# A change to a kernel

A Trainium2 kernel in raw Bass. Each change is traced through the code before it is run; then its result is given, and at the end why.

## The inputs

From the reference program:

~~~python
kernel_name = 'mk_seq_postln_d2_jaxref_r4_4c2688'
~~~

The reference program's inputs, by name, type and shape:

~~~text
L0_attn_x: float32 [2, 1024, 512]
L0_attn_Wk: float32 [512, 512]
L0_attn_Wv: float32 [512, 512]
L0_attn_Wr: float32 [512, 512]
L0_attn_Wo: float32 [512, 512]
L0_attn_time_decay: float32 [16, 32]
L0_attn_time_first: float32 [16, 32]
L0_ffn_SU_ug: float32 [512]
L0_ffn_SU_dp: float32 [2048]
L0_ffn_Wscale_ug: float32 [4096]
L0_ffn_Wscale_dp: float32 [512]
L0_ffn_W_up: float32 [2048, 512]
L0_ffn_W_gate: float32 [2048, 512]
L0_ffn_W_down: float32 [512, 2048]
L1_attn_qkv_w: float32 [1536, 512]
L1_attn_qkv_b: float32 [1536]
L1_attn_out_w: float32 [512, 512]
L1_attn_out_b: float32 [512]
L1_ffn_router_w: float32 [8, 512]
L1_ffn_shared_gate: float32 [352, 512]
L1_ffn_shared_up: float32 [352, 512]
L1_ffn_shared_down: float32 [512, 352]
L1_ffn_w_gate: float32 [8, 352, 512]
L1_ffn_w_up: float32 [8, 352, 512]
L1_ffn_w_down: float32 [8, 512, 352]
~~~

## The kernel

This version passes the check below. Parts that the changes do not touch are left out, as marked.

~~~python
import math
from contextlib import ExitStack
import numpy as np
import concourse.bass as bass
from concourse import mybir
ALU = mybir.AluOpType
ACT = mybir.ActivationFunctionType
AX = mybir.AxisListType
F32 = mybir.dt.float32
F32R = mybir.dt.float32r
BF16 = mybir.dt.bfloat16
U32 = mybir.dt.uint32
P = 128
C = 512
KT = C // P
TOKENS = 2048
BATCHES = 2
SEQ = TOKENS // BATCHES
TB = 512
NB = TOKENS // TB
TT = TB // P
# ... lines 22 to 24 left out
DMA = 16
def at_least(eng, sem, value):
    if isinstance(value, int) and value <= 0:
        return
    eng.wait_ge(sem, value)
def alone(eng):
    eng.nop(nofuse=True)
class Bench:
    def __init__(self, nc, tag):
        self.nc, self.tag, self.ctx, self.sems = nc, tag, ExitStack(), []
# ... lines 35 to 43 left out
    def next_at(self):
        return -(-self.nc.sbuf_base // ALIGN) * ALIGN
    def overlay(self, name, shape, offset, dt=F32):
        return self.nc.alloc_sbuf_tensor_at(self.tag + name, shape, dt, offset=offset)
    def psum(self, name, shape, dt=F32):
        return self.ctx.enter_context(self.nc.psum_tensor(self.tag + name, shape, dt))
    def sem(self, name):
        self.sems.append(self.nc.alloc_semaphore(self.tag + name))
        return self.sems[-1]
    def block(self):
        self.ctx.callback(self.clear)
        return self.ctx.enter_context(self.nc.Block())
# ... lines 56 to 58 left out
class Laid(Bench):
    def __init__(self, outer, tag):
        self.nc, self.tag, self.sems, self.at = outer.nc, tag, outer.sems, 0
    def sb(self, name, shape, dt=F32):
        size = int(np.prod(shape[1:])) * (2 if dt is BF16 else 4)
        t = self.overlay(name, shape, self.at, dt)
        self.at += -(-size // ALIGN) * ALIGN
        return t
    def next_at(self):
        return self.at
# ... lines 69 to 75 left out
class LayerNorm:
    def __init__(self, b, src, dst, slots=1, act_scales=False, res=None):
        self.slots, self.act_scales = slots, act_scales
        self.src, self.dst = (d.rearrange("(t p) c -> p t c", p=P) for d in (src, dst))
        self.res = res or b.sb("ln_res", [P, slots * TT, C])
        self.stats = b.sb("ln_stats", [P, TT, 6])
        self.mv = b.sb("ln_mv", [P, TT, 2])
        self.rstd = b.sb("ln_rstd", [P, TT])
        self.half = b.sb("ln_half", [P, TT])
        self.shift = b.sb("ln_shift", [P, TT])
        self.shift_ready = b.sem("ln_shift_ready")
        self.half_set = b.sem("ln_half_set")
        self.loaded = b.sem("ln_loaded")
        self.stored = b.sem("ln_stored")
        self.added = b.sem("ln_added")
        self.stats_taken = b.sem("ln_stats_taken")
        self.mv_taken = b.sem("ln_mv_taken")
        self.veps = b.sem("ln_veps")
        self.rooted = b.sem("ln_rooted")
# ... lines 95 to 100 stand in the diff
        at_least(eng, self.stored, (i - self.slots + 1) * DMA)
        if self.slots > 1 and not (isinstance(i, int) and i == 0):
# ... lines 103 to 108 stand in the diff
        if self.last(i):
            for t in range(TT):
                eng.wait_ge(self.scaled, i * TT + t + 1)
                eng.dma_start(self.dst[:, i * TT + t, :], self.tile(i, t)).then_inc(self.stored, DMA)
# ... lines 113 to 119 stand in the diff
        pool.memset(self.half[:, :], -0.5).then_inc(self.half_set, 1)
# ... lines 121 to 127 stand in the diff
        if self.act_scales:
            at_least(dve, self.shift_ready, i * 2)
        alone(dve)
        dve.bn_stats(self.stats[:, t, :], tile).then_inc(self.stats_taken, 1)
        dve.wait_ge(self.stats_taken, i * TT + t + 1)
        alone(dve)
        dve.bn_aggr(self.mv[:, t, :], self.stats[:, t, :]).then_inc(self.mv_taken, 1)
        if self.last(i) and t and not self.act_scales:
            self.scale_tile(dve, i, t - 1, t)
    def root(self, pool, i):
        if isinstance(i, int) and i == 0:
            pool.wait_ge(self.half_set, 1)
# ... lines 140 to 144 left out
    def root_tiles(self, pool, i, lo, hi, before):
# ... lines 146 to 153 left out
        if self.act_scales:
# ... lines 155 to 180 left out
def time_mix(nc, a, dst):
    PROJ = 3
    HIGHEST, LOWEST, MOST = math.exp(10.0), math.exp(-10.0), 1e11
    with Bench(nc, "tm_") as b:
# ... lines 185 to 212 left out
        ln = LayerNorm(b, a["x"], dst, slots=2, act_scales=True)
        w_dram = [a[n].rearrange("(k p) c -> p k c", p=P) for n in ("WkT", "WvT", "WrT", "WoT")]
        x_dram = a["xT"].rearrange("(k p) t -> p k t", p=P)
        block = b.block()
        @block.sync
        def _(sp):
            def load_x(i):
                at_least(sp, x_hi_ready, i)
                at_least(sp, x_lo_ready, i)
                sp.dma_start(raw_x[:, :, :], x_dram[:, :, bass.ds(i * TB, TB)]).then_inc(x_loaded, DMA)
# ... lines 223 to 236 left out
            ln.load(sp, 0)
            load_x(2)
            ln.load(sp, 1)
            with sp.Fori(3, NB) as i:
                load_x(i)
                ln.store(sp, i - 3)
                ln.load(sp, i - 1)
            ln.store(sp, NB - 3)
            ln.load(sp, NB - 1)
# ... lines 246 to 248 left out
        @block.gpsimd
# ... lines 250 to 275 left out
        @block.scalar
# ... lines 277 to 346 left out
        @block.tensor
# ... lines 348 to 390 left out
        @block.vector
        def _(dve):
# ... lines 393 to 404 left out
            def chain(i, m):
                s, j = i * KT + m, m % 2
                dve.wait_ge(clipped, s + 1)
                dve.tensor_tensor(wt[:, j, 0:1], wt[:, j, 0:1], first[:, m, bass.ds(i, 1)], ALU.mult)\
# ... lines 409 to 426 left out
                dve.tensor_scalar(den_carry[:, m:m + 1], den[:, j, TB - 1:TB], keep[:, bass.ds(i, 1)], None, ALU.mult)\
                    .then_inc(carry_set, 1)
                dve.wait_ge(num_ready, s + 1)
                dve.tensor_scalar(num_carry[:, m:m + 1], num[:, j, TB - 1:TB], keep[:, bass.ds(i, 1)], None, ALU.mult)\
# ... lines 431 to 477 left out
def earlier(i, per, n, slots=2):
    return i * per + (max(n - slots + 1, 0) if isinstance(n, int) else n - slots + 1)
def hadamard(n):
    h = np.ones((1, 1), np.int64)
    while h.shape[0] < n:
        h = np.block([[h, h], [h, -h]])
    return h
class Fold:
# ... lines 486 to 492 left out
    def __init__(self, b, nc, down, down_at, z, spare_at, banks, had_r):
        self.down_hi, self.down_lo = down
        self.rows, self.crossed = (b.overlay(n, [P, NCH, C], down_at + k * NCH * C * 4) for k, n in enumerate(("rows", "crossed")))
        spare = [b.overlay(f"spare{k}", [P, C], spare_at + k * C * 4, F32R) for k in range(2)]
        self.v_hi, self.v_lo = ([part[:, k, :] for k in range(KT)] + [more[:, :]] for part, more in zip(z, spare))
        self.scale = b.overlay("scale", [P, C], spare_at + 2 * C * 4)
        self.banks, self.had = banks, had_r
        self.had_high = b.sb("had_high", [P, P], F32R)
        self.same_low = b.sb("same_low", [P, self.HIGH])
        self.su_in, self.su = b.sb("su_dp_in", [P, NCH]), b.sb("su_dp", [P, NCH])
        self.scratch = nc.dram_tensor("down_rows", [FF, C], F32, kind="Internal").ap()
        self.raw_loaded = [b.sem(f"wd_loaded{k}") for k in range(4)]
        self.scale_loaded, self.su_loaded, self.su_ready = b.sem("scale_loaded"), b.sem("su_dp_loaded"), b.sem("su_dp_ready")
        self.low_ready, self.high_ready = b.sem("same_low_ready"), b.sem("had_high_ready")
        self.c_hi_ready, self.c_lo_ready, self.c_mixed, self.c_ready = (
            b.sem(n) for n in ("cross_hi_ready", "cross_lo_ready", "cross_mixed", "crossed_ready"))
        self.rows_stored = b.sem("down_rows_stored")
        self.rows_back = [b.sem(f"down_rows_back{k}") for k in range(PAIRS)]
        self.v_hi_ready, self.v_lo_ready, self.mixed = b.sem("v_hi_ready"), b.sem("v_lo_ready"), b.sem("fold_mixed")
        self.hi_ready, self.lo_ready = b.sem("down_hi_ready"), b.sem("down_lo_ready")
    def load(self, sp, a):
        n = NCH // 4
        for k in range(4):
            sp.dma_start(self.rows[:, k * n:(k + 1) * n, :], a["WdT"].rearrange("(q l) n -> q l n", l=NCH)[:, k * n:(k + 1) * n, :])\
                .then_inc(self.raw_loaded[k], DMA)
        sp.dma_start(self.su_in[:, :], a["SU_dp"]).then_inc(self.su_loaded, DMA)
# ... lines 519 to 525 left out
    def store_after(self, sp, n):
        for k, at in enumerate(self.STORE_AFTER):
            if at == n:
                self.store(sp, k)
    def bring_back_after(self, sp, n):
        for k, at in enumerate(self.BACK_AFTER):
            if at == n:
                sp.wait_ge(self.rows_stored, len(self.STORED) * DMA)
                sp.dma_start(self.rows[:, 2 * k:2 * k + 2, :], self.scratch.rearrange("(c p) n -> p c n", p=P)[:, 2 * k:2 * k + 2, :])\
# ... lines 535 to 548 left out
    def cross_high(self, act, g):
        for l in self.group(g):
            act.wait_ge(self.raw_loaded[l // 4], DMA)
            at_least(act, self.c_mixed, l - self.RING + 1)
            act.activation(self.v_hi[l % self.RING], self.rows[:, l, :], ACT.Copy).then_inc(self.c_hi_ready, 1)
    def cross_low(self, dve, g):
        for l in self.group(g):
            dve.wait_ge(self.c_hi_ready, l + 1)
            at_least(dve, self.c_mixed, l - self.RING + 1)
            dve.tensor_tensor(self.v_lo[l % self.RING], self.rows[:, l, :], f32(self.v_hi[l % self.RING]), ALU.subtract)\
# ... lines 559 to 576 left out
    def v_high(self, act, k):
        for c in self.pair(k):
            act.wait_ge(self.rows_back[k], DMA)
            at_least(act, self.mixed, c - KT + 1)
            act.activation(self.v_hi[c % KT], self.rows[:, c, :], ACT.Copy).then_inc(self.v_hi_ready, 1)
    def v_low(self, dve, k):
        for c in self.pair(k):
            at_least(dve, self.mixed, c - KT + 1)
            dve.wait_ge(self.v_hi_ready, c + 1)
            dve.tensor_tensor(self.v_lo[c % KT], self.rows[:, c, :], f32(self.v_hi[c % KT]), ALU.subtract)\
# ... lines 587 to 606 left out
def feed_forward(nc, a, src, dst, ident_in):
    with Bench(nc, "ff_") as b:
        down_at = b.next_at()
        down = b.pair("down", [P, NCH, C])
        turned_at = b.next_at()
        turned_in = b.sb("turned_in", [P, TT, C])
        z_hi, z_lo = b.pair("z", [P, KT, TB])
        x_at = b.next_at()
        x_hi, x_lo = b.pair("x", [P, KT, TB])
        fly = [b.overlay(f"fly{s}", [P, KT, TB], x_at + s * KT * TB * 4) for s in range(2)]
# ... lines 617 to 637 left out
        ln = LayerNorm(b, src, dst)
        fold = Fold(b, nc, down, down_at, (z_hi, z_lo), turned_at, aux, had_r[:, :])
        block = b.block()
        R = 2 * KT
        GATE, UP = 0, 1
        def chunks(eng, i, steps, end=PAIRS):
# ... lines 644 to 648 left out
            with eng.Fori(1, end) as q:
# ... lines 650 to 652 left out
        @block.sync
        def _(sp):
            def stage(i):
                at_least(sp, aux_done, i * R)
                sp.dma_start(turned_in[:, :, :], src.rearrange("(t p) c -> p t c", p=P)[:, bass.ds(i * TT, TT), :])\
                    .then_inc(staged, DMA)
            def first_block():
                chunk(0, 0, 0)
                chunk(0, 0, 1)
                fold.load(sp, a)
# ... lines 663 to 670 left out
                ln.load(sp, 0)
# ... lines 672 to 676 left out
            def block_steps(i, more):
# ... lines 678 to 684 left out
                ln.load(sp, i)
# ... lines 686 to 700 left out
        @block.gpsimd
# ... lines 702 to 720 left out
        @block.scalar
        def _(act):
# ... lines 723 to 735 left out
            def block_steps(i, more):
                def steps(q, n, ahead=True):
                    for j in range(2):
                        act.wait_ge(ug_done, (i * NCH + n + j) * 2 + 1)
                        at_least(act, h_lo_ready, i * NCH + n + j - 1)
                        act.activation(hf[:, j, :], gate[j][:, :], ACT.Silu,
                                       scale=sc[:, GATE, bass.ds(n + j, 1)]).then_inc(g_ready, 1)
# ... lines 743 to 747 left out
                        act.activation(h_hi[:, bass.ds(n + j, 1), :], hf[:, j:j + 1, :], ACT.Copy).then_inc(h_hi_ready, 1)
# ... lines 749 to 776 left out
        @block.tensor
# ... lines 778 to 861 left out
        @block.vector
        def _(dve):
# ... lines 864 to 866 left out
            def butterflies(i):
                assert KT == 4
                dve.wait_ge(signed, (i + 1) * KT)
                for lev in range(2):
                    src, dst = (fly[(lev + n) % 2][:, :, :].rearrange("p (g two e) n -> p g two e n", two=2, e=1 << lev)
                                for n in range(2))
                    for n, op in enumerate((ALU.add, ALU.subtract)):
                        dve.tensor_tensor(dst[:, :, n], src[:, :, 0], src[:, :, 1], op).then_inc(flown, 1)
# ... lines 875 to 887 left out
            def block_steps(i, more):
                def steps(q, n):
                    for j in range(2):
# ... lines 891 to 895 left out
                        dve.scalar_tensor_tensor(hf[:, j, :], up[j][:, :], sc[:, UP, bass.ds(n + j, 1)], hf[:, j, :],
# ... lines 897 to 901 left out
                        dve.tensor_tensor(h_lo[:, bass.ds(n + j, 1), :], hf[:, j:j + 1, :],
                                          f32(h_hi[:, bass.ds(n + j, 1), :]), ALU.subtract).then_inc(h_lo_ready, 1)
# ... lines 904 to 933 left out
HEADS, HD = 16, 32
HG = P // HD
UNITS = BATCHES * HEADS // HG
# ... lines 937 to 943 left out
class Maxima:
    def __init__(self, b, q_parts, k_parts, v_in):
        self.q_parts, self.k_parts, self.v_in = q_parts, k_parts, v_in
        self.qp, self.kp, self.vv, self.at = [], [], [], []
        for _ in range(SLOTS - 1):
            self.add_slot(b)
        self.loaded = [b.sem(f"loaded{s}") for s in range(SLOTS)]
        self.tops = b.sb("tops", [P, HG, QT])
        self.tops2 = b.sb("tops2", [P, HG, QT - TT])
        self.neg_hi, self.neg_lo = b.pair("neg", [HG * QT, P])
        self.ident, self.mask = b.sb("ident", [P, P]), b.sb("mask", [P, TB])
        self.bank = [b.psum(f"mx{s}", [P, TB]) for s in range(2)]
        self.small_loaded, self.open_set, self.ones_set = (b.sem(n) for n in ("small_loaded", "open_set", "ones_set"))
        self.piece_done, self.piece_read, self.tops_ready, self.tops_turned = (
            b.sem(n) for n in ("piece_done", "piece_read", "tops_ready", "tops_turned"))
        self.neg_hi_ready, self.neg_lo_ready = b.sem("neg_hi_ready"), b.sem("neg_lo_ready")
        self.rows_loaded = b.sem("rows_loaded")
    LOADS = 7
    def add_slot(self, b):
        n = len(self.qp)
        self.at.append(b.next_at())
# ... lines 965 to 970 left out
    def load_part(self, sp, u, n):
        j = u % SLOTS
        if n == self.LOADS - 1:
            dst, source = self.vv[j][:, :, :], self.v_in[u].rearrange("(t p) c -> p t c", p=P)
        else:
            stack, parts, order = ((self.qp, self.q_parts, (0, 1, 0)), (self.kp, self.k_parts, (0, 0, 1)))[n // 3]
            dst = f32(stack[j][(n % 3) * HD:(n % 3 + 1) * HD, :, :])
            source = parts[order[n % 3]][u * P:(u + 1) * P, :].rearrange("(h d) t -> d h t", h=HG)
        sp.dma_start(dst, source).then_inc(self.loaded[j], DMA)
    def load(self, sp, u):
        for n in range(self.LOADS):
            self.load_part(sp, u, n)
    def load_rows(self, sp, u):
        for n, (part, ready) in enumerate(((self.neg_hi, self.neg_hi_ready), (self.neg_lo, self.neg_lo_ready))):
# ... lines 985 to 987 left out
    def set_ones(self, eng, j):
        eng.memset(f32(self.kp[j][R_MAX:R_MAX + HD, :, :]), 1.0).then_inc(self.ones_set, 1)
# ... lines 990 to 992 left out
    def piece(self, pe, u, j, c, n):
        h, qt, lo, hi = PIECES[n]
        bank = self.bank[n % len(self.bank)]
        if n == 0:
            at_least(pe, self.neg_hi_ready, u)
            at_least(pe, self.neg_lo_ready, u)
            pe.wait_ge(self.loaded[j], (c + 1) * self.LOADS * DMA)
# ... lines 1000 to 1030 left out
def qkv(nc, a, src, q_parts, k_parts, v_out, mx):
# ... lines 1032 to 1034 left out
    with Bench(nc, "qkv_") as b:
# ... lines 1036 to 1043 left out
        whole = b.sb("whole", [P, 2, TB])
# ... lines 1045 to 1056 left out
        block = b.block()
        src_t = src.rearrange("(t p) c -> p t c", p=P)
        @block.sync
        def _(sp):
            def stage(i):
                at_least(sp, turned, i * KT)
                sp.dma_start(turned_in[:, :, :], src_t[:, bass.ds(i * TT, TT), :]).then_inc(staged, DMA)
# ... lines 1064 to 1074 left out
            def block_steps(i, more, unit_in=None):
                if more:
                    stage(i + 1)
                rows = (i // (NB // BATCHES)) * C
                cols = (i % (NB // BATCHES)) * TB
                for n in range(NQK):
                    j = n % 2
                    for part, ready, outs in ((part_hi, hi_ready, 0), (part_lo, lo_ready, 1)):
                        dst = (q_parts if n < KT else k_parts)[outs]
                        sp.wait_ge(ready, i * NQK + n + 1)
                        sp.dma_start(dst[bass.ds(rows + (n % KT) * P, P), bass.ds(cols, TB)], f32(part[:, j, :]))\
# ... lines 1086 to 1088 left out
                for t in range(TT):
                    sp.wait_ge(v_ready, i * TT + t + 1)
                    unit = (i // (NB // BATCHES)) * KT
                    sp.dma_start(v_out[bass.ds(unit, KT), bass.ds(cols + t * P, P), :].rearrange("g p c -> p g c"),
# ... lines 1093 to 1107 left out
        @block.gpsimd
# ... lines 1109 to 1123 left out
        @block.scalar
# ... lines 1125 to 1147 left out
        @block.tensor
# ... lines 1149 to 1205 left out
        @block.vector
        def _(dve):
# ... lines 1208 to 1223 left out
            def block_steps(i, more):
                cols = (i % (NB // BATCHES)) * TB
                for n in range(NQK):
# ... lines 1227 to 1230 left out
                    dve.scalar_tensor_tensor(whole[:, j, :], bank[j][:, :], bias[:, n:n + 1],
                                             rope[:, bass.ds(cols, TB)], ALU.add, ALU.mult).then_inc(whole_ready, 1)
# ... lines 1233 to 1247 left out
class OutWeights:
    def __init__(self, b):
        self.raw = b.sb("raw", [P, KT, C])
        self.weights_at = b.next_at()
        self.w = b.pair("w", [P, KT, C])
        self.bias = b.sb("bias", [P, C])
        self.loaded, self.bias_loaded = b.sem("loaded"), b.sem("bias_loaded")
        self.hi_ready, self.lo_ready = b.sem("hi_ready"), b.sem("lo_ready")
    def load(self, sp, a):
        sp.dma_start(self.raw[:, :, :], a["outT"].rearrange("(k p) c -> p k c", p=P)).then_inc(self.loaded, DMA)
        sp.dma_start(self.bias[:, :], a["out_bias"].partition_broadcast(P)).then_inc(self.bias_loaded, DMA)
    def high(self, act):
        act.wait_ge(self.loaded, DMA)
        act.activation(self.w[0][:, :, :], self.raw[:, :, :], ACT.Copy).then_inc(self.hi_ready, 1)
    def low(self, dve):
# ... lines 1263 to 1278 stand in the diff
        self.loaded = [b.sem(f"o_loaded{s}") for s in range(2)]
        self.hi_ready, self.lo_ready = b.sem("o_hi_ready"), b.sem("o_lo_ready")
        self.done, self.biased = b.sem("o_done"), b.sem("biased")
    def load(self, sp, i, pv_done):
        if i < 2:
            sp.wait_ge(pv_done, self.spare_free)
        else:
            sp.wait_ge(self.hi_ready, (i - 1) * KT)
            sp.wait_ge(self.lo_ready, (i - 1) * KT)
        sp.wait_ge(self.o_stored[i % 2], (i // 2 + 1) * (UNITS // BATCHES) * DMA)
        rows = (i // 2) * C
        sp.dma_start(self.raw[i % 2][:, :, :], self.o_in[rows:rows + C, (i % 2) * TB:(i % 2 + 1) * TB].rearrange("(k p) t -> p k t", p=P))\
            .then_inc(self.loaded[i % 2], DMA)
    def high(self, act, i, ks, pv_done):
        for k in ks:
            if k == 0:
                act.wait_ge(self.loaded[i % 2], (i // 2 + 1) * DMA)
                if i == 1:
                    act.wait_ge(pv_done, self.later_free)
                at_least(act, self.done, (i - 1) * TT)
            act.activation(self.hi[i % 2][:, k, :], self.raw[i % 2][:, k, :], ACT.Copy).then_inc(self.hi_ready, 1)
    def low(self, dve, i, ks):
        for k in ks:
            dve.wait_ge(self.hi_ready, i * KT + k + 1)
            at_least(dve, self.done, (i - 1) * TT)
            dve.tensor_tensor(self.lo[i % 2][:, k, :], self.raw[i % 2][:, k, :], f32(self.hi[i % 2][:, k, :]), ALU.subtract)\
                .then_inc(self.lo_ready, 1)
# ... lines 1306 to 1313 stand in the diff
        if i == 0:
            pe.wait_ge(self.ow.hi_ready, 1)
            pe.wait_ge(self.ow.lo_ready, 1)
            pe.wait_ge(self.mx.piece_read, UNITS * NP)
            pe.wait_ge(self.mx.neg_lo_ready, UNITS)
        for t in range(TT):
            at_least(pe, self.ln.added, (i - 1) * TT + t + 1)
            for k in range(KT):
                if t == 0:
                    pe.wait_ge(self.hi_ready, i * KT + k + 1)
                    pe.wait_ge(self.lo_ready, i * KT + k + 1)
                mm = product3(pe, self.bank[t][:, :], (self.hi[i % 2], self.lo[i % 2]), self.ow.w,
                              lambda u: u[:, k, t * P:(t + 1) * P], lambda u: u[:, k, :], k == 0, k == KT - 1)
# ... lines 1327 to 1338 left out
def attend(nc, a, src, dst, o_out, mx, ow, result):
    ROWS = R_MAX + 2
    QC = SEQ // TB
    STEPS = [(qc, j) for qc in range(QC) for j in range((qc + 1) * TT)]
    NS = len(STEPS)
    DIAGS = sum(j >= qc * TT for qc, j in STEPS)
    LAST_PIECES, TURN_STEP, FRONT = 8, 9, 12
    LAG = 2
    PT = LAG + 1
    ST = 3
    DIVIDE_CHUNKS = 4
    CHUNK = TB // DIVIDE_CHUNKS
    DIVIDE_LAST, DIVIDE_FIRST = 2, 7
    OW_STEP, SPLITS = 1, {6: [(0, (0, 1))], 7: [(0, (2, 3))], 8: [(1, (0, 1))], 9: [(1, (2, 3))]}
    assert NS % PT == 0 and NS * HG % ST == 0 and NP % 3 == 0 and QC == 2 and (UNITS - 2) % SLOTS == 0
# ... lines 1354 to 1359 stand in the diff
        st = [b.psum(f"st{s}", [P, TB]) for s in range(ST)]
        mx.bank.append(b.psum("mx2", [P, TB]))
        num, den = b.psum("num", [P, TB]), b.psum("den", [P, TB])
        ones_small_set = b.sem("ones_small_set")
        scores_done, exp_done, masked = b.sem("scores_done"), b.sem("exp_done"), b.sem("masked")
        pv_done, copied = b.sem("pv_done"), b.sem("copied")
        inverted, divided = b.sem("inverted"), b.sem("divided")
# ... lines 1367 to 1373 stand in the diff
        block = b.block()
        def diag(s):
            qc, j = STEPS[s]
            return (j - qc * TT) * P if j >= qc * TT else None
        def diags(s):
            return sum(diag(k) is not None for k in range(s))
        ENDS = [s for s in range(NS) if s == NS - 1 or STEPS[s + 1][0] != STEPS[s][0]]
        def pieces_at(u, s):
            if s <= LAST_PIECES:
                begin = FRONT if u else 0
                count = NP - begin
                lo, hi = (begin + count * n // (LAST_PIECES + 1) for n in (s, s + 1))
                return [(u + 1, n) for n in range(lo, hi)] if u + 1 < UNITS else []
            if s <= TURN_STEP or u + 2 >= UNITS:
                return []
            after = NS - 1 - TURN_STEP
            lo, hi = (FRONT * n // after for n in (s - TURN_STEP - 1, s - TURN_STEP))
            return [(u + 2, n) for n in range(lo, hi)]
        def place(g):
            return g // NS, g % NS
        @block.sync
        def _(sp):
            def store(u, qc):
                sp.wait_ge(divided, u * QC + qc + 1)
                sp.dma_start(o_out[u * P:(u + 1) * P, qc * TB:(qc + 1) * TB], num_sb[:, qc, :])\
                    .then_inc(o_stored[qc], DMA)
            ow.load(sp, a)
            for u in range(UNITS):
                if u + 2 < UNITS:
                    at_least(sp, pv_done, u * NS)
                    mx.load(sp, u + 2)
                if u == UNITS - 1:
                    out.load(sp, 0, pv_done)
                    out.load(sp, 1, pv_done)
                for n in range(PER_UNIT):
                    if u:
                        narrow.store(sp, (u - 1) * PER_UNIT + n)
                    narrow.load(sp, u * PER_UNIT + n)
                if u:
                    store(u - 1, 1)
                if u + 1 < UNITS:
                    mx.load_rows(sp, u + 1)
# ... lines 1416 to 1427 stand in the diff
            narrow.finish(sp)
            expert_sync(sp)
        @block.gpsimd
        def _(pool):
            pool.memset(ones[:, :], 1.0).then_inc(ones_small_set, 1)
            pool.wait_ge(ones_small_set, 1)
            mx.set_ones(pool, SLOTS - 1)
            pool.wait_ge(mx.ones_set, SLOTS)
            for u in range(UNITS):
                for s in range(NS):
                    if s == TT:
                        for n in range(PER_UNIT):
# ... lines 1440 to 1442 left out
                    pool.wait_ge(exp_done, (u * NS + s + 1) * HG)
# ... lines 1444 to 1448 left out
        @block.scalar
        def _(act):
            def copy_out(u, qc):
                act.wait_ge(pv_done, u * NS + ENDS[qc] + 1)
                at_least(act, o_stored[qc], u * DMA)
                act.activation(den_sb[:, qc, :], den[:, :], ACT.Copy).then_inc(copied, 1)
                act.activation(num_sb[:, qc, :], num[:, :], ACT.Copy).then_inc(copied, 1)
            def exps(u, s):
                off = diag(s) or 0
                at_least(act, pv_done, u * NS + s - LAG)
                for h in range(HG):
                    act.wait_ge(scores_done, (u * NS + s) * HG + h + 1)
                    act.activation(pt[:, s % PT, h, off:TB], st[(s * HG + h) % ST][:, off:TB], ACT.Exp,
                                   scale=SCALE).then_inc(exp_done, 1)
            for g in range(UNITS * NS):
                u, s = place(g)
                exps(u, s)
                if g >= LAG and place(g - LAG)[1] in ENDS:
                    ended, at = place(g - LAG)
                    copy_out(ended, ENDS.index(at))
                if s == TURN_STEP and u + 1 < UNITS:
                    mx.negate_high(act, u + 1)
                if u == UNITS - 1:
                    if s == OW_STEP:
                        ow.high(act)
                    for i, ks in SPLITS.get(s, ()):
                        out.high(act, i, ks, pv_done)
            copy_out(UNITS - 1, QC - 1)
            out.high(act, 2, range(KT), pv_done)
            out.scale(act, 0)
            out.high(act, 3, range(KT), pv_done)
            out.scale(act, 1)
            expert_scalar(act)
        @block.tensor
        def _(pe):
            def scores(u, s):
# ... lines 1485 to 1488 left out
                for h in range(HG):
                    at_least(pe, exp_done, (u * NS + s) * HG + h + 1 - ST)
                    pe.matmul(st[(s * HG + h) % ST][:, off:TB], kp[j][0:ROWS, h, kt * P:(kt + 1) * P],
# ... lines 1492 to 1495 left out
            def pv(u, s):
                qc, kt = STEPS[s]
                off = diag(s) or 0
                pe.wait_ge(exp_done, (u * NS + s + 1) * HG)
# ... lines 1500 to 1504 left out
                for total, lhs in ((num, None), (den, ones)):
                    for h in range(HG):
                        rows = slice(h * HD, (h + 1) * HD)
                        mm = pe.matmul(total[rows, off:TB], vv[u % SLOTS][:, kt, rows] if lhs is None else lhs[:, :],
                                       pt[:, s % PT, h, off:TB], start=first, stop=last, skip_group_check=True)
                mm.then_inc(pv_done, 1)
            pe.wait_ge(ones_small_set, 1)
            for g in range(UNITS * NS):
# ... lines 1513 to 1519 left out
                if s == TURN_STEP and u + 1 < UNITS:
                    mx.turn(pe, u + 1)
            for g in range(UNITS * NS - LAG, UNITS * NS):
# ... lines 1523 to 1526 left out
        @block.vector
        def _(dve):
# ... lines 1529 to 1535 left out
            for g in range(UNITS * NS):
# ... lines 1537 to 1539 left out
                if s == LAST_PIECES and u + 1 < UNITS:
                    mx.join(dve, u + 1)
                if s == TURN_STEP and u + 1 < UNITS:
# ... lines 1543 to 1545 left out
                if u == UNITS - 1:
                    if s == OW_STEP:
                        ow.low(dve)
# ... lines 1549 to 1552 left out
            for chunk in range(DIVIDE_CHUNKS):
                invert(UNITS - 1, 1, chunk)
# ... lines 1555 to 1560 left out
def attention(nc, a, src, dst, result):
    def scratch(name, shape, dt=F32):
        return nc.dram_tensor(name, shape, dt, kind="Internal").ap()
    q_parts = [scratch(f"q_{n}", [UNITS * P, SEQ]) for n in ("hi", "lo")]
    k_parts = [scratch(f"k_{n}", [UNITS * P, SEQ]) for n in ("hi", "lo")]
    v = scratch("v_tokens", [UNITS, SEQ, P])
    o = scratch("attended", [UNITS * P, SEQ])
    with Bench(nc, "mx_") as b:
        b.ctx.callback(b.clear)
        mx = Maxima(b, q_parts, k_parts, v)
        qkv(nc, a, src, q_parts, k_parts, v, mx)
        with Bench(nc, "ow_") as c:
            c.ctx.callback(c.clear)
            ow = OutWeights(c)
            attend(nc, a, src, dst, o, mx, ow, result)
EXPERTS = 8
INNER = 352
MC = [min(P, INNER - c) for c in range(0, INNER, P)]
NM = len(MC)
LAST = MC[-1]
TOPK = 2
ENTRIES = NT * TOPK
TILES = ENTRIES + EXPERTS - 1
class NarrowWeights:
    BUFFERS = 3
    def __init__(self, nc, b, a):
        self.pieces = [(e, g) for e in range(EXPERTS) for g in range(3)]
        self.gu = nc.dram_tensor("expert_gu_bf", [EXPERTS, P, 2, KT * INNER], BF16, kind="Internal").ap()
        self.d = nc.dram_tensor("expert_d_bf", [EXPERTS, P, NM * C], BF16, kind="Internal").ap()
        self.a = a
        self.raw = [b.sb(f"raw{s}", [P, NM * C]) for s in range(self.BUFFERS)]
        self.cast = [b.sb(f"cast{s}", [P, NM * C], BF16) for s in range(self.BUFFERS)]
        self.loaded = [b.sem(f"loaded{s}") for s in range(self.BUFFERS)]
        self.stored = [b.sem(f"stored{s}") for s in range(self.BUFFERS)]
        self.narrowed = b.sem("narrowed")
    def cols(self, n):
        return KT * INNER if self.pieces[n][1] < 2 else NM * C
    def load(self, sp, n):
        e, g = self.pieces[n]
        sp.wait_ge(self.narrowed, n - self.BUFFERS + 1) if n >= self.BUFFERS else None
        source = self.a["expert_gu"][e][:, g].rearrange("p k n -> p (k n)") if g < 2 \
            else self.a["expert_d"][e].rearrange("p m n -> p (m n)")
        sp.dma_start(self.raw[n % self.BUFFERS][:, 0:self.cols(n)], source).then_inc(self.loaded[n % self.BUFFERS], DMA)
    def narrow(self, pool, n):
        s = n % self.BUFFERS
        pool.wait_ge(self.loaded[s], (n // self.BUFFERS + 1) * DMA)
        at_least(pool, self.stored[s], (n // self.BUFFERS) * DMA)
        pool.tensor_copy(self.cast[s][:, 0:self.cols(n)], self.raw[s][:, 0:self.cols(n)]).then_inc(self.narrowed, 1)
    def store(self, sp, n):
# ... lines 1610 to 1612 left out
        sp.dma_start(self.gu[e][:, g] if g < 2 else self.d[e], self.cast[s][:, 0:self.cols(n)]).then_inc(self.stored[s], DMA)
    def finish(self, sp):
        for s in range(self.BUFFERS):
            sp.wait_ge(self.stored[s], len(range(s, len(self.pieces), self.BUFFERS)) * DMA)
def experts(b, a, src, dst, narrow, mx, ow, out, banks, freed):
# ... lines 1618 to 1622 left out
    rows_x = b.nc.dram_tensor("expert_rows", [ENTRIES * P, C], BF16, kind="Internal").ap()
    rows_y = b.nc.dram_tensor("expert_out", [(ENTRIES + TILES) * P, C], BF16, kind="Internal").ap()
    b.at = mx.at[0] + 2 * KT * TB * 4 + KT * TB * 8
    gu_at = b.next_at()
# ... lines 1627 to 1629 left out
    x_at = b.next_at()
# ... lines 1631 to 1633 left out
    assert b.at <= ow.weights_at
    b.at = ow.weights_at
    e_at = b.next_at()
# ... lines 1637 to 1639 left out
    y_in = b.overlay("y_in", [P, NT, TOPK, C], e_at, BF16)
    assert b.at <= mx.at[2] + 2 * HG * SEQ * 4
    b.at = mx.at[2] + 2 * HG * SEQ * 4
    in_at = b.next_at()
    turned_in = b.sb("turned_in", [P, TT, C])
    sh = b.sb("sh_whole", [P, 2, TB])
    sh_at = b.next_at()
    sh_hi, sh_lo = b.pair("sh", [P, SHB, NM, TB])
    raw_d = b.overlay("raw_d", [P, NM, C], b.next_at() - NM * C * 4)
    raw_at = b.next_at()
    raw_gu = b.overlay("raw_gu", [P, 2, KT, INNER], raw_at)
    raw_router = b.overlay("raw_router", [P, KT, EXPERTS], raw_at + 2 * KT * INNER * 4)
    diag = b.sb("diag", [P, NT, TOPK, P], BF16)
    spot_at = b.next_at()
# ... lines 1654 to 1662 left out
    small_at = b.next_at()
    b.at = mx.at[0]
    e_d = b.sb("e_d", [P, EXPERTS, NM, C], BF16)
    res_at = [b.next_at(), x_at, x_at + KT * TB * 4, in_at]
    res = [b.sb("res0", [P, TT, C])] + [b.overlay(f"res{i}", [P, TT, C], res_at[i]) for i in range(1, NB)]
    res_lo = [b.overlay(f"res_lo{i}", [P, TT, C], at, F32R) for i, at in enumerate(res_at)]
    assert b.at <= gu_at
# ... lines 1670 to 1673 left out
    res_hi = [b.overlay(f"res_hi{t}", [P, C], at, F32R) for t, at in enumerate(homes)]
    b.at = small_at
    late = [gu_at]
    def later(name, shape, dt=F32):
        t = b.overlay(name, shape, late[0], dt)
        late[0] += -(-int(np.prod(shape[1:])) * (4 if dt is F32 else 2) // ALIGN) * ALIGN
        return t
    where = later("where", [P, ENTRIES, TILES], BF16)
    sent = later("sent", [P, ENTRIES, 2, TILES], BF16)
    over = later("over", [P, EXPERTS, ENTRIES])
    own_first = later("own_first", [P, TOPK, NT, EXPERTS])
    passed = later("passed", [P, TILES, EXPERTS])
    late[0] = gu_at
    x_row = [later(f"x_row{s}", [P, C], BF16) for s in range(RING)]
    x_t = [later(f"x_t{s}", [P, KT, P], BF16) for s in range(2)]
    sig = [later(f"sig{s}", [P, INNER]) for s in range(2)]
    he = [later(f"he{s}", [P, NM * P], BF16) for s in range(2)]
    he_t = [later(f"he_t{s}", [P, NM, P], BF16) for s in range(2)]
    y_row = [later(f"y_row{s}", [P, C], BF16) for s in range(YRING)]
# ... lines 1693 to 1701 left out
    before = b.sb("before", [P, NT + 1, EXPERTS], BF16)
# ... lines 1703 to 1713 left out
    assert b.at <= 229344
# ... lines 1715 to 1742 left out
        b.sem(n) for n in ("he_ready", "he_t_done", "he_t_ready", "down_done", "y_ready"))
# ... lines 1744 to 1747 left out
    stats_taken, mv_taken, rooted, inverted, shift_ready, scaled, stored = (
        b.sem(n) for n in ("stats_taken", "mv_taken", "rooted", "inverted", "shift_ready", "scaled", "stored"))
    src_t, dst_t = (d.rearrange("(t p) c -> p t c", p=P) for d in (src, dst))
# ... lines 1751 to 1755 left out
    ROOTS = [(n, n + 2) for n in range(0, NT - 2, 2)] + [(NT - 2, NT - 1), (NT - 1, NT)]
    def roots_before(n):
        return 1 + next(r for r, (lo, hi) in enumerate(ROOTS) if lo <= n < hi)
    def chunk_done(eng, c):
        i, pos = c // NM, c % NM
        if pos == NM - 1:
            eng.wait_ge(x_free, (i + 1) * KT)
        else:
            eng.wait_ge(gu_done, i * (NM - 1) + pos + 1)
# ... lines 1765 to 1770 left out
    def on_sync(sp):
# ... lines 1772 to 1776 left out
        def load_expert(e):
            sp.dma_start(e_gu[:, e, :, :, :].rearrange("p g k n -> p (g k n)"), narrow.gu[e].rearrange("p g n -> p (g n)"))\
                .then_inc(e_loaded, DMA)
            sp.dma_start(e_d[:, e, :, :].rearrange("p m n -> p (m n)"), narrow.d[e]).then_inc(e_loaded, DMA)
        def rows(i):
            sp.wait_ge(x_bf_ready, i + 1)
            for k in range(TOPK):
                at = rows_x[i * TT * TOPK * P:(i + 1) * TT * TOPK * P, :].rearrange("(t k p) c -> k p t c", k=TOPK, p=P)
                sp.dma_start(at[k], x_bf[:, :, :]).then_inc(rows_stored, DMA)
        sp.wait_ge(ow.hi_ready, 1)
        sp.wait_ge(ow.lo_ready, 1)
        sp.dma_start(ident[:, :], a["ident"]).then_inc(small_loaded, DMA)
# ... lines 1789 to 1800 stand in the diff
        stage(1)
        out.ln.finish(sp)
        sp.dma_start(res[0][:, :, :], src_t[:, 0:TT, :]).then_inc(res_loaded[0], DMA)
        for i in range(1, NB):
            load_expert(2 * i - 2)
            load_expert(2 * i - 1)
            rows(i)
            if i < NB - 1:
                stage(i + 1)
        load_expert(EXPERTS - 2)
        load_expert(EXPERTS - 1)
        sp.wait_ge(x_free, NB * KT)
        for i in range(1, NB):
            if i == NB - 1:
                sp.wait_ge(x_bf_ready, NB)
            sp.dma_start(res[i][:, :, :], src_t[:, i * TT:(i + 1) * TT, :]).then_inc(res_loaded[i], DMA)
# ... lines 1817 to 1824 left out
        for n, t in enumerate(FINAL):
            sp.wait_ge(scaled, n + 1)
            sp.dma_start(dst_t[:, t, :], res[t // TT][:, t % TT, :]).then_inc(stored, DMA)
        sp.wait_ge(stored, NT * DMA)
    def on_gpsimd(pool):
# ... lines 1830 to 1856 left out
        def fetch(q):
            if q >= RING:
                pool.wait_ge(x_t_done, q - RING + 1)
            pool.indirect_dma_start(x_row[q % RING][:, :], None, rows_x[:, :],
                                    bass.IndirectOffsetOnAxis(ap=row_from[:, q:q + 1], axis=0))\
                .then_inc(x_row_in[q % RING], DMA)
        def send(q):
            pool.wait_ge(y_ready, q + 1)
            pool.indirect_dma_start(rows_y[:, :], bass.IndirectOffsetOnAxis(ap=row_to[:, q:q + 1], axis=0),
# ... lines 1866 to 1875 left out
    def on_scalar(act):
# ... lines 1877 to 1880 left out
                act.activation(x_hi[:, k, :], aux[k % 2][:, :], ACT.Copy).then_inc(x_hi_ready, 1)
        def shared(i, pos):
            c, m = i * NM + pos, ORDER[pos]
            rows, s = MC[m], c % 2
            chunk_done(act, c)
            at_least(act, sh_hi_ready, c - 1)
            at_least(act, sh_lo_ready, c - 1)
            act.activation(sh[0:rows, s, :], gate[s][0:rows, :], ACT.Sigmoid).then_inc(sig_ready, 1)
            if pos == 0:
                at_least(act, logits_turned, i)
                act.activation(logits_t[LAST:LAST + EXPERTS, :], gate[s][LAST:LAST + EXPERTS, :], ACT.Copy)\
                    .then_inc(logits_ready, 1)
            act.wait_ge(sh_ready, c + 1)
            if i >= SHB:
                act.wait_ge(sd_done, (i - SHB + 1) * TT)
            act.activation(sh_hi[0:rows, i % SHB, m, :], sh[0:rows, s, :], ACT.Copy).then_inc(sh_hi_ready, 1)
        def take_y(q):
            act.wait_ge(down_done, q + 1)
            at_least(act, y_out[q % YRING], (q // YRING) * DMA)
            act.activation(y_row[q % YRING][:, :], dn[q % 2][:, :], ACT.Copy).then_inc(y_ready, 1)
        def res_high(t):
            if t == 0:
                act.wait_ge(sd_taken, len(EARLY_DOWN))
            if t == LATE_TILES[0]:
                act.wait_ge(res_loaded[NB - 1], DMA)
                act.wait_ge(sent_done, 1)
            act.activation(res_hi[t][:, :], res[t // TT][:, t % TT, :], ACT.Copy, scale=2.0 if t in LATE_TILES else 1.0)\
                .then_inc(res_hi_ready, 1)
        act.wait_ge(raw_loaded, DMA)
        act.activation(sg_hi[:, :, 0:INNER], raw_gu[:, 0], ACT.Copy).then_inc(sw_hi, 1)
# ... lines 1911 to 1939 left out
        def scale(r):
            lo, hi = ROOTS[r]
            act.wait_ge(shift_ready, r + 1)
            for n in range(lo, hi):
                row = res[FINAL[n] // TT][:, FINAL[n] % TT, :]
                act.activation(row, final_bank[n % BANKS][:, :], ACT.Identity, bias=shift[:, n:n + 1], scale=rstd[:, n:n + 1]).then_inc(scaled, 1)
        for r, (lo, hi) in enumerate(ROOTS):
# ... lines 1947 to 1951 left out
    def on_tensor(pe):
# ... lines 1953 to 1963 left out
        def shared_gu(i, pos, between):
            c, m = i * NM + pos, ORDER[pos]
            rows, s = MC[m], c % 2
            g_rows = rows + (EXPERTS if m == NM - 1 else 0)
# ... lines 1968 to 1974 left out
            for k in range(KT):
# ... lines 1976 to 1984 left out
                mm = product3(pe, up[s][0:rows, :], (su_hi, su_lo), (x_hi, x_lo),
                              lambda u: u[:, k, m * P:m * P + rows], lambda u: u[:, k, :], k == 0, k == KT - 1)
# ... lines 1987 to 2008 left out
        def shared_down(i, t, bank, last):
            pe.wait_ge(sh_hi_ready, (i + 1) * NM)
            pe.wait_ge(sh_lo_ready, (i + 1) * NM)
            for m, rows in enumerate(MC):
                mm = product3(pe, bank[:, :], (sh_hi, sh_lo), (sd_hi, sd_lo),
                              lambda u: u[0:rows, i % SHB, m, t * P:(t + 1) * P], lambda u: u[0:rows, m, :],
# ... lines 2015 to 2037 left out
        pe.wait_ge(freed, UNITS * 2 * 2)
# ... lines 2039 to 2104 left out
        def down(q, e):
            pe.wait_ge(he_t_ready, q + 1)
            at_least(pe, y_ready, q - 1)
            for m, rows in enumerate(MC):
                mm = pe.matmul(dn[q % 2][:, :], he_t[q % 2][0:rows, m, :], e_d[0:rows, e, m, :],
# ... lines 2110 to 2137 left out
        for n, t in enumerate(LATE_TILES):
# ... lines 2139 to 2144 left out
        for n, t in enumerate(FINAL):
# ... lines 2146 to 2153 left out
    def on_vector(dve):
# ... lines 2155 to 2159 left out
        def shared(i, pos):
            c, m = i * NM + pos, ORDER[pos]
            rows, s = MC[m], c % 2
            dve.wait_ge(sig_ready, c + 1)
            dve.tensor_tensor(sh[0:rows, s, :], up[s][0:rows, :], sh[0:rows, s, :], ALU.mult).then_inc(sh_ready, 1)
            dve.wait_ge(sh_ready, c + 1)
            dve.wait_ge(sh_hi_ready, c + 1)
            dve.tensor_tensor(sh_lo[0:rows, i % SHB, m, :], sh[0:rows, s, :], f32(sh_hi[0:rows, i % SHB, m, :]), ALU.subtract)\
# ... lines 2168 to 2293 left out
        def take_down(n):
# ... lines 2295 to 2298 left out
            row = res[i][:, t, :]
# ... lines 2300 to 2369 left out
        def res_low(t):
            low, whole = (r[t // TT][:, t % TT, :] for r in (res_lo, res))
# ... lines 2372 to 2394 left out
        def invert(r):
            at = slice(*ROOTS[r])
            dve.wait_ge(rooted, r + 1)
            dve.reciprocal(rstd[:, at], root[:, at]).then_inc(inverted, 1)
            dve.wait_ge(inverted, r + 1)
            dve.scalar_tensor_tensor(shift[:, at], mv[:, at, 0], -1.0, rstd[:, at], ALU.mult, ALU.mult).then_inc(shift_ready, 1)
        for n, t in enumerate(FINAL):
# ... lines 2402 to 2405 left out
            for r, (lo, hi) in enumerate(ROOTS):
# ... lines 2407 to 2421 left out
def outer_weights(down):
    rows = np.zeros((NM * P, C), down.dtype)
    rows[:INNER] = down.T
    return rows.reshape(NM, P, C).transpose(1, 0, 2)
# ... lines 2426 to 2430 left out
def lay_out(d):
# ... lines 2432 to 2435 left out
    at = np.arange(P)
    return {
# ... lines 2438 to 2451 left out
        "causal": np.where(at[None, :] > at[:, None], -1e30, 0.0).astype(np.float32),
# ... lines 2453 to 2473 left out
~~~

## The check

Each version is built for the chip and then run in the instruction-level simulator with its race detector on. The run must end, and the outputs must be finite and agree with the reference within bounds. A version can fail by a data race, a semaphore race, a deadlock, NaN or inf, wrong values, a read of memory that it has not written, or a refusal by the build. The simulator fills memory that was never written with NaN and refuses most reads of bytes that still belong to an earlier tile.

## Change 1, to the kernel above

~~~diff
--- before.py
+++ after.py
@@ -95,6 +95,8 @@
         self.scaled = b.sem("ln_scaled")
     def rows(self, i, t=0, count=1):
         return bass.ds((i % self.slots) * TT + t if self.slots > 1 else t, count)
+    def block(self, i):
+        return self.res[:, self.rows(i, 0, TT), :]
     def tile(self, i, t):
         return self.res[:, self.rows(i, t), :].rearrange("p o c -> p (o c)")
     def load(self, eng, i):
@@ -103,6 +105,8 @@
             eng.wait_ge(self.added, (i - 1) * TT + 1)
         alone(eng)
         eng.dma_start(self.res[:, self.rows(i, 0, TT), :], self.src[:, bass.ds(i * TT, TT), :]).then_inc(self.loaded, DMA)
+    def wait_loaded(self, eng, i):
+        eng.wait_ge(self.loaded, (i + 1) * DMA)
     def last(self, i):
         return isinstance(i, int) and i == NB - 1
     def store(self, eng, i):
@@ -113,7 +117,7 @@
             return
         eng.wait_ge(self.scaled, (i + 1) * TT)
         alone(eng)
-        eng.dma_start(self.dst[:, bass.ds(i * TT, TT), :], self.res[:, self.rows(i, 0, TT), :]).then_inc(self.stored, DMA)
+        eng.dma_start(self.dst[:, bass.ds(i * TT, TT), :], self.block(i)).then_inc(self.stored, DMA)
     def finish(self, eng):
         eng.wait_ge(self.stored, (NB - 1 + TT) * DMA)
     def prepare(self, pool):
@@ -121,7 +125,7 @@
     def add(self, dve, i, t, term):
         tile = self.tile(i, t)
         if t == 0:
-            dve.wait_ge(self.loaded, (i + 1) * DMA)
+            self.wait_loaded(dve, i)
         dve.tensor_tensor(tile, term, tile, ALU.add).then_inc(self.added, 1)
         dve.wait_ge(self.added, i * TT + t + 1)
         at_least(dve, self.rooted, i)
@@ -1263,16 +1267,28 @@
         dve.wait_ge(self.hi_ready, 1)
         dve.tensor_tensor(self.w[1][:, :, :], self.raw[:, :, :], f32(self.w[0][:, :, :]), ALU.subtract)\
             .then_inc(self.lo_ready, 1)
+class Kept(LayerNorm):
+    def __init__(self, b, src, dst, pairs):
+        LayerNorm.__init__(self, b, src, dst, slots=2, act_scales=True, res=pairs[0])
+        self.pairs = pairs
+        self.loaded = [b.sem(f"ln_loaded{i}") for i in range(NB)]
+    def block(self, i):
+        return self.pairs[i // 2][:, (i % 2) * TT:(i % 2 + 1) * TT, :]
+    def tile(self, i, t):
+        return self.pairs[i // 2][:, (i % 2) * TT + t, :]
+    def load(self, eng, i):
+        eng.dma_start(self.block(i), self.src[:, i * TT:(i + 1) * TT, :]).then_inc(self.loaded[i], DMA)
+    def wait_loaded(self, eng, i):
+        eng.wait_ge(self.loaded[i], DMA)
 class Outcome:
-    def __init__(self, b, src, dst, o_in, o_stored, ow, mx, last_bank, freed):
+    def __init__(self, b, src, dst, o_in, o_stored, ow, mx, last_bank, last_at, freed):
         size = KT * TB * 4
         spare, later = mx.at[2], mx.at[0]
         assert UNITS - 2 < SLOTS * 2 + 1 and (UNITS - 2) % SLOTS == 0
         self.raw = [b.overlay(f"raw_o{s}", [P, KT, TB], spare + s * size) for s in range(2)]
         self.hi, self.lo = ([b.overlay(f"o_{n}{s}", [P, KT, TB], at, F32R) for s, at in enumerate((spare + k * size, later + (k - 2) * size))]
                             for n, k in (("hi", 2), ("lo", 3)))
-        self.ln = LayerNorm(b, src, dst, slots=2, act_scales=True,
-                            res=b.overlay("ln_res", [P, 2 * TT, C], later + 2 * size))
+        self.ln = Kept(b, src, dst, [b.overlay(f"ln_res{n}", [P, 2 * TT, C], at) for n, at in enumerate((later + 2 * size, last_at))])
         self.bank = mx.bank + [last_bank]
         self.o_in, self.o_stored, self.ow, self.mx = o_in, o_stored, ow, mx
         self.spare_free, self.later_free = freed
@@ -1306,8 +1322,8 @@
     def add_bias(self, pool, i):
         if i == 0:
             pool.wait_ge(self.ow.bias_loaded, DMA)
-        pool.wait_ge(self.ln.loaded, (i + 1) * DMA)
-        rows = self.ln.res[:, self.ln.rows(i, 0, TT), :]
+        self.ln.wait_loaded(pool, i)
+        rows = self.ln.block(i)
         pool.tensor_tensor(rows, rows, self.ow.bias[:, :].rearrange("p (o c) -> p o c", o=1).to_broadcast([P, TT, C]), ALU.add)\
             .then_inc(self.biased, 1)
     def project(self, pe, i, after=None):
@@ -1354,6 +1370,7 @@
     with Bench(nc, "at_") as b:
         mx.add_slot(b)
         qp, kp, vv = mx.qp, mx.kp, mx.vv
+        pt_at = b.next_at()
         pt = b.sb("pt", [P, PT, HG, TB])
         num_sb, den_sb = b.sb("num_sb", [P, QC, TB]), b.sb("den_sb", [P, QC, TB])
         ones = b.sb("ones", [P, HD])
@@ -1367,7 +1384,7 @@
         o_stored = [b.sem(f"o_stored{s}") for s in range(QC)]
         narrow = NarrowWeights(nc, b, a)
         PER_UNIT = len(narrow.pieces) // UNITS
-        out = Outcome(b, src, dst, o_out, o_stored, ow, mx, st[0], ((UNITS - 2) * NS, (UNITS - 1) * NS))
+        out = Outcome(b, src, dst, o_out, o_stored, ow, mx, st[0], pt_at, ((UNITS - 2) * NS, (UNITS - 1) * NS))
         banks = [num, mx.bank[0]], [den, mx.bank[1]], [mx.bank[2], st[0]], [st[1], st[2]]
         expert_sync, expert_gpsimd, expert_scalar, expert_tensor, expert_vector = experts(
             Laid(b, "ex_"), a, dst, result, narrow, mx, ow, out, banks, copied)
@@ -1416,12 +1433,15 @@
                 else:
                     sp.wait_ge(pv_done, out.later_free)
                     out.ln.load(sp, 0)
+                    out.ln.load(sp, 1)
                     for n in range(PER_UNIT):
                         narrow.store(sp, u * PER_UNIT + n)
                 store(u, 0)
             store(UNITS - 1, 1)
+            sp.wait_ge(pv_done, UNITS * NS)
+            out.ln.load(sp, 2)
+            out.ln.load(sp, 3)
             out.load(sp, 2, pv_done)
-            out.ln.load(sp, 1)
             out.load(sp, 3, pv_done)
             for qc in range(QC):
                 sp.wait_ge(o_stored[qc], UNITS * DMA)
@@ -1789,12 +1809,10 @@
         sp.dma_start(raw_gu[:, :, :, :], a["shared_gu"]).then_inc(raw_loaded, DMA)
         sp.dma_start(raw_router[:, :, :], a["router"]).then_inc(router_loaded, DMA)
         out.ln.store(sp, 0)
-        out.ln.load(sp, 2)
         stage(0)
         sp.dma_start(raw_d[:, :, :], a["shared_d"]).then_inc(raw_d_loaded, DMA)
         sp.dma_start(causal[:, :], a["causal"]).then_inc(small_loaded, DMA)
         out.ln.store(sp, 1)
-        out.ln.load(sp, 3)
         out.ln.store(sp, 2)
         out.ln.store(sp, 3)
         rows(0)
~~~

### Trace

1. The hunks, in order.
 - `LayerNorm.block(i)` names the rows of block i. `wait_loaded` wraps the wait on `loaded`. `store` and `add` now use them.
 - New `Kept(LayerNorm)` takes a list `pairs` of two [P, 2*TT, C] tensors, four semaphores `ln_loaded0..3`, and overrides `block`, `tile`, `load` and `wait_loaded`.
 - `Outcome` gains `last_at`. `self.ln` becomes `Kept` over `ln_res0` at `later + 2 * size` and `ln_res1` at `last_at`.
 - `add_bias` uses `wait_loaded` and `block`.
 - `attend` records `pt_at = b.next_at()` before `pt` and passes it as `last_at`.
 - On sync: `ln.load(sp, 1)` moves up beside load 0. Loads 2 and 3 come after a new `sp.wait_ge(pv_done, UNITS * NS)`.
 - In the experts' sync program, `ln.load(sp, 2)` and `ln.load(sp, 3)` are removed.

2. The base class. For `slots=1`, `rows(i, 0, TT)` gives `ds(0, 4)`. For `slots=2` in `time_mix`, it gives `(i % 2) * 4`. `block(i)` returns the same slice the store used before, and `wait_loaded` waits for the same `(i + 1) * DMA`. Those two users are unchanged, and `Bench.block` belongs to another class.

3. Indices in `Kept`. Block 0 is pair 0 rows 0..3, block 1 is pair 0 rows 4..7, block 2 is pair 1 rows 0..3, block 3 is pair 1 rows 4..7. `tile(i, t)` gives [P, C], the shape of the base class's rearranged tile. Each `loaded[i]` gets one increment of 16 and each waiter waits for 16, so no second DMA can fill the count. The inherited `store` calls `self.block(i)` for 0..2 and `self.tile(3, t)` for the last block; both resolve to the overrides. `finish` waits `(4 - 1 + 4) * 16 = 112`: three whole stores and four tile stores, still right.

4. Does the moved load 1 hit something live? It writes `later + 3 * size` .. `later + 4 * size`, with `size = 4*512*4 = 8192` and `later = mx.at[0]`, slot 0. `UNITS = 2*16/4 = 8`. `SLOTS` is 3, since `SLOTS - 1` slots come first, `add_slot` adds one more, and `mx.at[2]` is that one. Unit 6 is the last in slot 0, and `later_free = (UNITS - 1) * NS` means all of its pv steps are complete. Load 0 goes into the same slot under the same wait. The suspicion closes on `sp.wait_ge(pv_done, out.later_free)`.

5. Do loads 2 and 3 hit a live `pt`? `pt` is `[P, 3, 4, 512]` fp32, 24,576 bytes; `ln_res1` is `2*4*512*4 = 16,384` bytes, so it stays inside `pt` and off `num_sb`. The last reader of `pt` is pv, which increments `pv_done` on its last matmul, and the Trainium skill's TensorE page says matmuls complete in program order. The total is `UNITS * NS`, exactly the value waited for. Each pv also waits for the exps that write its slot. The loads are therefore safe against the attention phase. The wait itself creates no cycle: the last pv steps need exps, masks and loads, all issued before this point of the sync program.

6. Is the region also given to the experts? Their buffers are laid by address. `b.at = mx.at[2] + 2 * HG * SEQ * 4` is `mx.at[2] + 32,768`. From there:
 - `turned_in` [P, TT, C]: 8,192 bytes, +32,768 .. +40,960.
 - `sh` [P, 2, TB]: 4,096 bytes, +40,960 .. +45,056.
 - `sh_hi`, `sh_lo` [P, SHB, NM, TB]: from +45,056, at least 6,144 bytes each.

7. Where is `pt_at` in the same measure? `mx.add_slot(b)` is the first allocation of `attend`, and `pt_at = b.next_at()` follows it at once. The lines of `add_slot` are left out, but the uses fix the sizes: `qp` and `kp` hold `HG * SEQ * 4 = 16,384` bytes each, and `vv` holds 8 token tiles of 128 fp32, 4,096 bytes. That gives `pt_at = mx.at[2] + 36,864`.
 So `ln_res1` covers +36,864 .. +53,248:
 - block 2, tiles 0 and 1: +36,864 .. +40,960, which is the upper half of `turned_in`, its tiles 2 and 3.
 - block 2, tiles 2 and 3: +40,960 .. +45,056, exactly `sh`.
 - block 3: +45,056 .. +53,248, inside `sh_hi` / `sh_lo`.

8. Are those experts' buffers written before blocks 2 and 3 are done? The sync program reads `out.ln.store(sp, 0)`, `stage(0)`, the `raw_d` and `causal` loads, `out.ln.store(sp, 1)`, `out.ln.store(sp, 2)`, `out.ln.store(sp, 3)`. The body of `stage` is in the omitted lines 1772 to 1776; by its name, by the other `stage` functions and by `src_t`, it fills `turned_in` with a block of `src`. Could a wait inside it protect block 2? A wait for block 2's store could never be met, because that store is issued later on the same queue. It would have to wait for `scaled` or `stored` of block 0 only, the data it reads. Whatever it waits for, the DMA is issued before the store of block 2.

9. The users of block 2 in that window. On GpSimd, `add_bias(pool, 2)` waits only for `loaded[2]` and reads and writes `block(2)`. On VectorE, `add(dve, 2, t, term)` reads and writes `tile(2, t)`; ScalarE's scaling follows, and `store(sp, 2)` reads it after `scaled` reaches 12. None of the printed waits is on the staging DMA, and the staging DMA has no reason to follow them. The store of block 2 is issued after `stage(0)`; the Trainium skill's DMA page says two DMAs are ordered only by a completion semaphore.

10. Did the old code have this overlap? There, blocks 2 and 3 reused `later + 2 * size` .. `later + 4 * size`, and `gu_at` starts at `mx.at[0] + 2*8192 + 16,384`, exactly `later + 4 * size`. The half of `turned_in` over `pt` then met only a dead `pt`. The new home is the sole cause.

11. Remaining places. `raw_gu` starts after the `sh` pair, at +57,344 or higher, beyond +53,248. `raw_d` ends there; with `SHB` 1 it would start at +51,200 and cut block 3, with `SHB` 2 or more it clears. `SHB` is not printed. Four more semaphores are allocated and their total cannot be formed. The `add_bias` operands are SBUF on GpSimd, which is legal.

12. Weighing. The loads themselves are well guarded, and the counts hold. The fault is the second home of `ln_res1`: `stage(0)` writes `turned_in` over tiles 0 and 1 of block 2 while GpSimd, VectorE, ScalarE and the store of block 2 have yet to use them. The overlap follows from 36,864 < 40,960. With the race detector on, this unordered pair should be reported before any output is compared; wrong values would be the later face of the same fault. The remaining doubt is the omitted body of `stage` and of `add_slot`.

Verdict before the run: it fails with a data race (chance of passing: 9 in 100).

### Result

The version failed with a data race.

~~~text
RaceCondition: Single-core race (core 0)
READ(after_attention) without proper synchronization with prior op WRITE(after_attention) that updates at_ln_stored to 16, but this READ only waited on at_ln_stored >= 0 since its last clear or decrement (17 increments before that are not counted). Both are SDMA packets (numbered per (queue, engine) ring, over the whole run, in the order their producers registered them): prior is packets on HWDGE queue of SP (qSPDynamicHW) engines 0,1,2,3,4,5,6,7,8,9,10,11,12,13,14,15 (#365 on engine 0); current is packets on HWDGE queue of SP (qSPDynamicHW) engines 0,1,2,3,4,5,6,7,8,9,10,11,12,13,14,15 (#366  [cut]
Prior Instruction I-7301 :  SP DMACopy out=[dt.float32@after_attention_set:[[512, 128], [65536, 4], [1, 512]]] in=[dt.float32@at_ln_res0_6946_set:[[4096, 128], [512, 4], [1, 512]]] queue=qSPDynamicHW mode=Copy oob_is_err=True cce_op=AluOpType.bypass single_packet=False ant_dge_precooked=True  update:S[at_ln_stored]+=16
Current Instruction I-7302 :  SP DMACopy out=[dt.float32@ex_turned_in_6963_set:[[2048, 128], [512, 4], [1, 512]]] in=[dt.float32@after_attention_set:[[512, 128], [65536, 4], [1, 512]]] queue=qSPDynamicHW mode=Copy oob_is_err=True cce_op=AluOpType.bypass single_packet=False ant_dge_precooked=True  update:S[ex_staged]+=16
~~~

## Trying a fix

I-7301, `out.ln.store(sp, 0)`, writes `after_attention` and raises `at_ln_stored` to 16; I-7302, `stage(0)`, reads it having waited for 0. The message is cut after engine 0's packet numbers. The removed `out.ln.load(sp, 2)` and `load(sp, 3)` waited, in `LayerNorm.load`, for (2 - 2 + 1) * 16 = 16 and 32, covering `stage(0)` and `stage(1)`; one queue does not order read after write. Both waits must return where those loads stood. Step 7's overlap is a second fault: `ln_res1` at +36,864 meets `turned_in`, ending at +40,960. Shifted 8,192 bytes it fills +45,056..+61,440, inside `pt`, past `sh`, and meets only `sh_hi`/`sh_lo`, likely with `SHB` at least 2. ScalarE must then finish all stores before its first `sh_hi` write; `sh_lo` follows `sh_hi_ready`.

~~~diff
--- before.py
+++ after.py
@@ -1371,5 +1371,5 @@
         mx.add_slot(b)
         qp, kp, vv = mx.qp, mx.kp, mx.vv
-        pt_at = b.next_at()
+        pt_at = b.next_at() + TT * C * 4
         pt = b.sb("pt", [P, PT, HG, TB])
         num_sb, den_sb = b.sb("num_sb", [P, QC, TB]), b.sb("den_sb", [P, QC, TB])
@@ -1810,8 +1810,10 @@
         sp.dma_start(raw_router[:, :, :], a["router"]).then_inc(router_loaded, DMA)
         out.ln.store(sp, 0)
+        sp.wait_ge(out.ln.stored, DMA)
         stage(0)
         sp.dma_start(raw_d[:, :, :], a["shared_d"]).then_inc(raw_d_loaded, DMA)
         sp.dma_start(causal[:, :], a["causal"]).then_inc(small_loaded, DMA)
         out.ln.store(sp, 1)
+        sp.wait_ge(out.ln.stored, 2 * DMA)
         out.ln.store(sp, 2)
         out.ln.store(sp, 3)
@@ -1912,4 +1914,6 @@
             if i >= SHB:
                 act.wait_ge(sd_done, (i - SHB + 1) * TT)
+            if c == 0:
+                out.ln.finish(act)
             act.activation(sh_hi[0:rows, i % SHB, m, :], sh[0:rows, s, :], ACT.Copy).then_inc(sh_hi_ready, 1)
         def take_y(q):
~~~

The waits for 16 and 32 count only stores already issued, so both staged reads follow their writes. The moved pair clears `turned_in` and `sh`, and 8,192 + 16,384 ends exactly with `pt`. The wait for 112 precedes every `sh_hi` write. It deadlocks if ScalarE scales blocks 2 or 3 after its first shared chunk, which the left-out lines may do; an `SHB` of 1 would also make `raw_d` collide. These weigh moderately. Chance of passing: 62 in 100.

The patched version passed the check.

The run confirms that the patched version passes; it was not run on a chip. It cures the reported race, but "Both waits must return where those loads stood" is too strong: `out.ln.finish(sp)` ahead of `stage(1)` would also order that read. The shift and the wait for 112 were not tested alone, and "meets only" rests on left-out lines. ScalarE's first `sh_hi` write no longer overlaps the stores.

## Why change 1 failed

The rule is from the Trainium skill's DMA page: a DMA that reads what an earlier one wrote must wait for its completion semaphore, since one queue does not order them. In the passing kernel the base `load` held that wait: it guarded the reuse of a result slot and also, silently, the DRAM read. `Kept.load` has none. A chip could therefore stage stale rows.

The trace in hindsight. It reached the outcome by a wrong cause. Step 1 listed the two removed loads, but no step listed the waits inside them.

Step 12's "The fault is the second home of `ln_res1`" is false as the reported cause; step 10's "The new home is the sole cause" holds for the overlap alone. Step 12's "this unordered pair should be reported" did not come about in this run: the report names `after_attention`. Step 8's "It would have to wait for `scaled` or `stored`" was a guess about an omitted body; the message shows no such wait on `at_ln_stored`.

The overlap recounts correctly (+36,864 .. +53,248), with the `add_slot` sizes inferred; no run reported it as a race. The patched version moves the region off `turned_in` and `sh` and orders the `sh_hi` writes after the stores, so by the same sizes it lacks that fault. `SHB` stays unprinted.

To carry over. When a change moves or overrides a helper that waits before its DMA, evaluate each removed wait and check which later instructions of the issuing engine, or of engines that wait for them, relied on it, including a DRAM read of rows that an earlier DMA stored.
